# A change to a kernel

A Trainium2 kernel in raw Bass for eight cores. Each change is traced through the code before it is run; then its result is given, and at the end why.

## The inputs

From the reference program:

~~~python
kernel_name = 'mk_sandwich_d1_jaxref_4096_0e8119'
def setup_inputs(seed: int = 0):
    np.random.seed(seed)
    _w = jnp.asarray
    def _L0_attn_setup():
        import jax, jax.numpy as jnp
        import numpy as np
        from jax import lax
        BLOCK_LEN = 128
        NEG_INF = -1000000000.0
        key = jax.random.key(seed)
        ks = jax.random.split(key, 8)
        N, L, Dm = (2, 8192, 4096)
        W, H, dh = (1024, 16, 64)
        s = lambda fan: 1.0 / np.sqrt(fan)
        return {'inputs': jax.random.normal(ks[0], (N, L, Dm), jnp.float32), 'conv_w': jax.random.normal(ks[1], (3, Dm, 3 * W), jnp.float32) * s(3 * Dm), 'conv_b': jnp.zeros((3 * W,), jnp.float32), 'wq': jax.random.normal(ks[2], (W, H, dh), jnp.float32) * s(W), 'bq': jnp.zeros((H, dh), jnp.float32), 'wk': jax.random.normal(ks[3], (W, H, dh), jnp.float32) * s(W), 'bk': jnp.zeros((H, dh), jnp.float32), 'wv': jax.random.normal(ks[4], (W, H, dh), jnp.float32) * s(W), 'bv': jnp.zeros((H, dh), jnp.float32), 'wo': jax.random.normal(ks[5], (H, dh, W), jnp.float32) * s(H * dh), 'bo': jnp.zeros((W,), jnp.float32), 'proj_w': jax.random.normal(ks[6], (W, Dm), jnp.float32) * s(W), 'proj_b': jnp.zeros((Dm,), jnp.float32)}
    _L0_attn_in = _L0_attn_setup()
    def _L0_ffn_setup():
        import jax, jax.numpy as jnp
        import numpy as np
        HID, INT, LAT, NE, K = (4096, 8192, 2048, 8, 2)
        LN_EPS = 1e-05
        def _layernorm(x, gamma, beta):
            mu = jnp.mean(x, axis=-1, keepdims=True)
            var = jnp.var(x, axis=-1, keepdims=True)
            return (x - mu) * jax.lax.rsqrt(var + LN_EPS) * gamma + beta
        key = jax.random.key(seed)
        ks = jax.random.split(key, 8)
        s = lambda d: 1.0 / np.sqrt(d)
        return {'hidden_states': jax.random.normal(ks[0], (4, 2048, HID), jnp.float32), 'gate_w': jax.random.normal(ks[1], (HID, NE), jnp.float32) * s(HID), 'up_w': jax.random.normal(ks[2], (HID, INT), jnp.float32) * s(HID), 'down_w': jax.random.normal(ks[3], (INT, HID), jnp.float32) * s(INT), 'fc1_w': jax.random.normal(ks[4], (HID, LAT), jnp.float32) * s(HID), 'fc2_w': jax.random.normal(ks[5], (LAT, HID), jnp.float32) * s(LAT), 'expert_w': jax.random.normal(ks[6], (LAT, LAT), jnp.float32), 'ln_gamma': jnp.ones((HID,), jnp.float32), 'ln_beta': jnp.zeros((HID,), jnp.float32)}
    _L0_ffn_in = _L0_ffn_setup()
    _d = {
        "L0_attn_inputs": _L0_attn_in["inputs"],
        "L0_attn_conv_w": _L0_attn_in["conv_w"],
        "L0_attn_conv_b": _L0_attn_in["conv_b"],
        "L0_attn_wq": _L0_attn_in["wq"],
        "L0_attn_bq": _L0_attn_in["bq"],
        "L0_attn_wk": _L0_attn_in["wk"],
        "L0_attn_bk": _L0_attn_in["bk"],
        "L0_attn_wv": _L0_attn_in["wv"],
        "L0_attn_bv": _L0_attn_in["bv"],
        "L0_attn_wo": _L0_attn_in["wo"],
        "L0_attn_bo": _L0_attn_in["bo"],
        "L0_attn_proj_w": _L0_attn_in["proj_w"],
        "L0_attn_proj_b": _L0_attn_in["proj_b"],
        "L0_ffn_gate_w": _L0_ffn_in["gate_w"],
        "L0_ffn_up_w": _L0_ffn_in["up_w"],
        "L0_ffn_down_w": _L0_ffn_in["down_w"],
        "L0_ffn_fc1_w": _L0_ffn_in["fc1_w"],
        "L0_ffn_fc2_w": _L0_ffn_in["fc2_w"],
        "L0_ffn_expert_w": _L0_ffn_in["expert_w"],
        "L0_ffn_ln_gamma": _L0_ffn_in["ln_gamma"],
        "L0_ffn_ln_beta": _L0_ffn_in["ln_beta"],
    }
    _x0 = _d["L0_attn_inputs"]
    _d["L0_attn_inputs"] = jax.random.normal(jax.random.fold_in(jax.random.key(seed), 1), (2, 4096, 4096), dtype=_x0.dtype)
    del _x0
    return _d
~~~

## The kernel

This version passes the check below. Parts that the changes do not touch are left out, as marked.

~~~python
import numpy as np
import concourse.bass as bass
import concourse.mybir as mybir
from concourse.bass_utils import run_bass_kernel_spmd
F32 = mybir.dt.float32
BF16 = mybir.dt.bfloat16
U8 = mybir.dt.uint8
AF = mybir.ActivationFunctionType
ALU = mybir.AluOpType
AX = mybir.AxisListType
T = 1024
NT = 8
D = 4096
DC = 32
W3C = 24
WDC = 8
HD = 16
PAIRS = 8
INTC = 64
LATC = 16
NE = 8
EPS = 1e-5
NEG = -1e9
POOL_B = 220928
CO_ID_BF = 0
CO_ID_F32 = 256
CO_MASK = 768
CO_ONES_BF = 1024
CO_STAGE = 1280
CO_ONES_F32 = 1792
# ... lines 31 to 46 stand in the diff
R_QT = 118528
R_KT = 134912
R_O = (151296, 200448)
R_WO = 159488
R_ATTNW = 175872
# ... lines 52 to 86 left out
E_EXP = 32
# ... lines 88 to 91 left out
GF = 7
GU = 32
# ... lines 94 to 107 left out
def fill_units():
    v = [("v", b, hv, "D") for b in range(NT) for hv in range(2)]
    out = [("k", p, 0, "A") for p in range(PAIRS)] + [("q", p, 0, "A") for p in range(PAIRS)]
    out += v[0:8]
    out += [("k", p, 1, "A") for p in range(PAIRS)] + [("q", p, 1, "A") for p in range(PAIRS)]
    out += v[8:16]
    out += [("o", m, 0, "A") for m in range(WDC)] + [("o", m, 1, "A") for m in range(WDC)]
    return out
UNITS = fill_units()
STEP_UNITS = (4, 4, 4, 3, 3, 3, 3, 3, 3, 2, 2, 2, 1, 1, 1, 1)
STEP_FIRST = tuple(16 + sum(STEP_UNITS[:i]) for i in range(NHB + 1))
def done_by(eng, n):
    return sum(1 for x in UNITS[:n] if x[3] == eng)
def unit_at(what, chunk, half):
# ... lines 122 to 130 stand in the diff
    "pj", "pea", "pev", "lx0", "lx1", "sq1", "mv1", "r1", "x2r", "sq2", "mv2", "r2", "t2r",
    "tg", "tga", "tgv", "sp0", "sp1",
    "gwl", "ggm", "gtop", "gdg", "gbm", "gbv",
    "m1", "e1", "fh", "mx", "exv", "st0", "st1", "st2", "st3", "moel",
    "ws0", "ws1", "ws2", "ws3", "ws4", "ws5", "sm", "sw", "scp", "dq", "eu", "hc", "hd", "hl",
    "gbl", "dg", "md", "du", "da", "ds", "cva", "cra", "cvb", "crb", "cok",
    "x2a", "x2b", "x2c", "x2d", "xb", "ffa", "fin", "oa", "ob", "oc", "od",
    "tb", "tw", "tp", "to",
)
class Tally:
    def __init__(self):
        self.v = 0
# ... lines 143 to 153 stand in the diff
    dwv = nc.dram_tensor("wv", [WDC, 128, 1024], F32, kind="ExternalInput").ap()
    dwo = nc.dram_tensor("wo", [PAIRS, 128, 1024], F32, kind="ExternalInput").ap()
    dproj = nc.dram_tensor("projw", [8, 128, D], F32, kind="ExternalInput").ap()
    dgate = nc.dram_tensor("gater", [128, DC, NE], F32, kind="ExternalInput").ap()
    dup = nc.dram_tensor("upw", [INTC, 128, DC, 128], F32, kind="ExternalInput").ap()
    ddown = nc.dram_tensor("downw", [FB, NGR, 128, 2048], F32, kind="ExternalInput").ap()
    dfc1 = nc.dram_tensor("fc1w", [LATC, 128, DC, 128], F32, kind="ExternalInput").ap()
    dexp = nc.dram_tensor("expw", [LATC, 128, LATC, 128], F32, kind="ExternalInput").ap()
    dconvb = nc.dram_tensor("convb", [128, W3C], F32, kind="ExternalInput").ap()
    dbq = nc.dram_tensor("bq", [128, PAIRS], F32, kind="ExternalInput").ap()
    dbk = nc.dram_tensor("bk", [128, PAIRS], F32, kind="ExternalInput").ap()
    dbv = nc.dram_tensor("bv", [1, 1024], F32, kind="ExternalInput").ap()
    dbo = nc.dram_tensor("bo", [128, PAIRS], F32, kind="ExternalInput").ap()
    dprojb = nc.dram_tensor("projb", [128, DC], F32, kind="ExternalInput").ap()
    dgam = nc.dram_tensor("gamma", [1, D], F32, kind="ExternalInput").ap()
    dbet = nc.dram_tensor("beta", [1, D], F32, kind="ExternalInput").ap()
    didb = nc.dram_tensor("id_bf", [128, 128], BF16, kind="ExternalInput").ap()
    didf = nc.dram_tensor("id_f32", [128, 128], F32, kind="ExternalInput").ap()
    dmask = nc.dram_tensor("mask", [128, 128], BF16, kind="ExternalInput").ap()
# ... lines 173 to 177 left out
    def bF(off, cols, parts=128):
        return pool[0:parts, off : off + cols * 4].bitcast(F32)
    def bB(off, cols, parts=128):
        return pool[0:parts, off : off + cols * 2].bitcast(BF16)
    ps8 = nc.alloc_psum_tensor("ps8", [128, 4096], F32).ap()
    ps8b = ps8.bitcast(BF16)
    pbf = [ps8[:, i * 512 : (i + 1) * 512] for i in range(8)]
    pbb = [ps8b[:, i * 1024 : (i + 1) * 1024] for i in range(8)]
    id_bf = bB(CO_ID_BF, 128)
    id_f32 = bF(CO_ID_F32, 128)
    mask = bB(CO_MASK, 128)
# ... lines 189 to 191 left out
    ones_f32 = bF(CO_ONES_F32, 128)
    convbT = bF(CO_STAGE, W3C)
    boT = bF(CO_STAGE + 96, PAIRS)
    bqT = bF(CO_STAGE + 128, PAIRS)
    bkT = bF(CO_STAGE + 160, PAIRS)
    pbT = bF(CO_STAGE + 192, DC)
    pbh = bB(CO_STAGE + 320, DC)
    pbl = bB(CO_STAGE + 384, DC)
    gate_sb = bB(CO_STAGE, DC * NE)
    bv_row = bF(R_BV, 1024, parts=1)
    bvh = bB(R_BV + 4096, 1024, parts=1)
    bvl = bB(R_BV + 6144, 1024, parts=1)
    stats = bF(CO_STATS, 128)
# ... lines 205 to 223 stand in the diff
    wo_sb = bB(R_WO, PAIRS * 1024)
    vh_sb = bB(R_VH, NT * 1024)
    qT = bB(R_QT, PAIRS * 1024)
    kT = bB(R_KT, PAIRS * 1024)
    o_fm = [bB(o, PAIRS * 512) for o in R_O]
    attnW = [bB(R_ATTNW + i * 8192, PAIRS * 512) for i in range(2)]
    proj_sb = [bB(R_PROJ + f * 8192, WDC * 512) for f in range(8)]
# ... lines 231 to 233 left out
    xt = [bF(o, D) for o in R_X]
# ... lines 235 to 265 left out
    cw = [sem[f"cw{s}"] for s in range(N_CONVSL)]
# ... lines 267 to 272 left out
    def slot_free(eng, g):
        if g < E_PAIR:
            eng.wait_ge(sem["m1"], 3 + g // 2)
        elif E_EXP <= g < E_UP:
            eng.wait_ge(sem["mx"], 2 * (g - E_EXP) + 2)
        elif g < E_DOWN:
# ... lines 279 to 283 left out
        else:
            f, gr = (g - E_DOWN) // NGR, (g - E_DOWN) % NGR
            if gr < NGR - 1:
                eng.wait_ge(sem["dg"], f * (NGR - 1) + gr + 1)
# ... lines 288 to 310 stand in the diff
        sy.wait_ge(sem["fm"], len(UNITS))
        sy.dma_start(xt[1], dx[128:256]).then_inc(sem["lx1"], 16)
        for t in range(NT):
            sy.wait_ge(sem["x2r"], t + 1)
            sy.dma_start(dx2sp[t], xt[t % 2]).then_inc(sem[f"sp{t % 2}"], 16)
            if t < NT - 2:
                sy.wait_ge(sem["t2r"], t + 1)
                sy.wait_ge(sem[f"sp{t % 2}"], 16 * (t // 2 + 1))
                sy.dma_start(xt[t % 2], dx[(t + 2) * 128 : (t + 3) * 128]).then_inc(sem[f"lx{t % 2}"], 16)
# ... lines 320 to 356 left out
            sy.dma_start(dout[(4 + t) * 128 : (5 + t) * 128, pc * 2048 : (pc + 1) * 2048],
                         x2f[t][:, pc * 2048 : (pc + 1) * 2048]).then_inc(outd[t], 16)
        sy.wait_ge(outd[0], 64)
        sy.wait_ge(outd[1], 64)
# ... lines 361 to 383 stand in the diff
        po.wait_ge(sem["om"], NHB)
        for f in range(6, 8):
            po.dma_start(proj_sb[f], dproj[f]).then_inc(sem[f"pw{f}"], 16)
        po.wait_ge(sem["fm"], len(UNITS))
        po.wait_ge(sem["fa"], done_by("A", len(UNITS)))
        po.wait_ge(sem["pbr"], 32)
        po.dma_start(gate_sb, dgate.rearrange("p a b -> p (a b)")).then_inc(sem["gwl"], 16)
        for g in range(E_DOWN):
            if g == 3:
                po.wait_ge(sem["pj"], 64)
            if g == 5:
                po.wait_ge(sem["tg"], 32)
            if PREV[g] is not None:
                slot_free(po, PREV[g])
            dst = wslot[slot_of(g)].rearrange("p (a b) -> p a b", a=16)
            if g < E_PAIR:
                src = dfc1[g // 2][:, (g % 2) * 16 : (g % 2) * 16 + 16, :]
            elif g < E_EXP:
                j, (top, kh) = (g - E_PAIR) // 4, ((1, 1), (1, 0), (0, 0), (0, 1))[g % 4]
                src = dfc1[2 + j + GF * top][:, kh * 16 : kh * 16 + 16, :]
            elif g < E_UP:
                src = dexp[g - E_EXP]
            else:
                j, (top, kh) = (g - E_UP) // 4, ((1, 1), (1, 0), (0, 0), (0, 1))[g % 4]
                src = dup[j + GU * top][:, kh * 16 : kh * 16 + 16, :]
            po.dma_start(dst, src).then_inc(ws[slot_of(g)], 16)
        for g in range(E_DOWN, E_END):
            slot_free(po, PREV[g])
            f, gr = (g - E_DOWN) // NGR, (g - E_DOWN) % NGR
            po.dma_start(wslot[slot_of(g)], ddown[f % FB, gr]).then_inc(ws[slot_of(g)], 16)
            if g == E_DOWN + 4:
                po.dma_start(gb_g, dgam.broadcast_to([128, D])).then_inc(sem["gbl"], 16)
                po.dma_start(gb_b, dbet.broadcast_to([128, D])).then_inc(sem["gbl"], 16)
        for c in range(8):
            t, pc = c // 2, c % 2
            xc = x2f[t][:, pc * 2048 : (pc + 1) * 2048]
# ... lines 420 to 430 stand in the diff
            te.wait_ge(sem["fv"], done_by("D", u - 1))
        if what == "v":
            for k in range(WDC):
                te.matmul(bank, c_fm[:, (16 + k) * 1024 + c * 128 : (16 + k) * 1024 + (c + 1) * 128],
                          wv_sb[:, k * 1024 + half * 512 : k * 1024 + half * 512 + 512],
                          start=(k == 0), stop=False)
            te.matmul(bank, ones_bf, bvh[:, half * 512 : half * 512 + 512], start=False, stop=False)
            it = te.matmul(bank, ones_bf, bvl[:, half * 512 : half * 512 + 512], start=False, stop=True)
        elif what == "o":
            for k in range(PAIRS):
                it = te.matmul(bank, wo_sb[:, k * 1024 + c * 128 : k * 1024 + (c + 1) * 128],
                               o_fm[half][:, k * 512 : (k + 1) * 512], start=(k == 0), stop=(k == PAIRS - 1))
        else:
            w_sb, first = (wk_sb, 8) if what == "k" else (wq_sb, 0)
            for k in range(WDC):
                it = te.matmul(bank, w_sb[:, k * 1024 + c * 128 : k * 1024 + (c + 1) * 128],
                               c_fm[:, (first + k) * 1024 + half * 512 : (first + k) * 1024 + half * 512 + 512],
                               start=(k == 0), stop=(k == WDC - 1))
        it.then_inc(sem["fm"], 1)
    def pe_scores(te, i):
        b, par = i // 2, i % 2
# ... lines 452 to 456 left out
        for j in range(8):
# ... lines 458 to 460 left out
            c0 = par * 1024 + (j % 2) * 512 + (j // 2) * 128
            it = te.matmul(ps8[:, c0 : c0 + 128], qT[rows, cols], kT[rows, cols], start=False, stop=(j >= 6))
        it.then_inc(sem["sc"], 1)
    def pe_o_transpose(te, i):
        te.wait_ge(sem["nm"], i + 1)
        for j in range(4):
            it = te.transpose(pbb[5][:, j * 128 : (j + 1) * 128], on[i % 2][:, j * 128 : (j + 1) * 128], id_bf)
        it.then_inc(sem["ot"], 1)
    def pe_t2_group(te, t, g):
# ... lines 470 to 480 left out
        it.then_inc(sem["tg"], 1)
    def pe_gate(te, t):
        h, c0 = t // 4, (t % 4) * 128
# ... lines 484 to 488 left out
        it.then_inc(sem["ggm"], 1)
    def pe_fc1_head(te, p):
        m, h = FC1_HEAD[p]
        for kh in range(2):
# ... lines 493 to 497 left out
        it.then_inc(sem["m1"], 1)
    def pair_bank(j, i):
        return 4 + (7 * j + i) % 4
    def pe_product(te, j, i, w, x):
# ... lines 502 to 504 left out
        it.then_inc(sem["sm"], 1)
    def pe_pair(te, j):
        g = first_granule(j)
        a22, a21, a11, a12 = (wslot[slot_of(g + i)] for i in range(4))
        up = j >= GF
# ... lines 510 to 554 left out
        if up:
# ... lines 556 to 560 left out
        pe_product(te, j, 5, a21, sum6)
        te.wait_ge(sem["sw"], 5 * j + 4)
        te.wait_ge(sem["scp"], 4 * j + 3)
        if j == 0:
            te.wait_ge(sem["fh"], 5)
# ... lines 566 to 611 stand in the diff
                pe_scores(te, i + 1)
            u0, u1 = STEP_FIRST[i], STEP_FIRST[i + 1]
            mid = u0 + (u1 - u0 + 1) // 2
            if i == 10:
                te.wait_ge(sem["wo"], 16)
                te.wait_ge(sem["oe"], 8)
            for u in range(u0, mid):
                pe_unit(te, u)
# ... lines 620 to 624 left out
            for j in range(8):
                it = te.transpose(pbb[4][:, j * 128 : (j + 1) * 128], pexp[par][:, j * 128 : (j + 1) * 128], id_bf)
            it.then_inc(sem["tr"], 1)
# ... lines 628 to 630 left out
            te.wait_ge(sem["fv"], done_by("D", unit_at("v", i // 2, par) + 1))
            if i >= 1:
                te.wait_ge(sem["oe"], i)
            for j in range(8):
                c0 = (i // 2) * 1024 + (8 * par + 2 * (j % 4) + j // 4) * 64
                it = te.matmul(pbf[5][:, j * 64 : (j + 1) * 64], pts[par][:, j * 128 : (j + 1) * 128],
                               vh_sb[:, c0 : c0 + 64], start=True, stop=True)
            it.then_inc(sem["om"], 1)
# ... lines 639 to 644 left out
        for t in range(NT):
            for f in range(8):
# ... lines 647 to 660 left out
                it.then_inc(sem["pj"], 1)
# ... lines 662 to 687 left out
        for m in range(LATC):
            g = E_EXP + m
            loaded(te, g)
            for h in range(2):
# ... lines 692 to 698 left out
                for k in range(LATC):
                    if n == 0 and k == 8:
                        te.wait_ge(sem["dq"], 8 * GF)
                    it = te.matmul(pbf[4 + (n + 1) % 4], wslot[slot_of(g)][:, k * 128 : (k + 1) * 128],
                                   lat[:, k * 1024 + h * 512 : k * 1024 + h * 512 + 512],
                                   start=(k == 0), stop=(k == LATC - 1))
                it.then_inc(sem["mx"], 1)
# ... lines 706 to 708 left out
        for f in range(16):
            ps = f // FB
            for gr in range(NGR):
# ... lines 712 to 719 left out
                for t in range(4):
                    bk = (f % 2) * 4 + t
                    if gr == 0 and f >= 2:
                        te.wait_ge(sem["da"], 4 * (f - 2) + t + 1)
                    for j in range(4):
# ... lines 725 to 729 left out
                        it = te.matmul(pbf[bk], lhs, wslot[slot_of(g)][:, j * 512 : (j + 1) * 512],
                                       start=(k == 0), stop=(k == 79))
                    if gr == NGR - 1:
                        it.then_inc(sem["md"], 1)
                if gr < NGR - 1:
# ... lines 735 to 758 stand in the diff
            se.wait_ge(sem["fm"], u + 1)
            if what == "q":
                se.activation(qT[:, c * 1024 + half * 512 : c * 1024 + half * 512 + 512], bank, AF.Identity,
                              bias=bqT[:, c : c + 1], scale=0.125).then_inc(sem["fa"], 1)
            elif what == "k":
                se.activation(kT[:, c * 1024 + half * 512 : c * 1024 + half * 512 + 512], bank, AF.Identity,
                              bias=bkT[:, c : c + 1], scale=1.0).then_inc(sem["fa"], 1)
            else:
                se.activation(attnW[half][:, c * 512 : (c + 1) * 512], bank, AF.Identity,
                              bias=boT[:, c : c + 1], scale=1.0).then_inc(sem["fa"], 1)
        def exp_heads(i, heads):
            par = i % 2
            for j in heads:
                it = se.activation(pexp[par][:, j * 128 : (j + 1) * 128],
# ... lines 773 to 779 stand in the diff
        exp_heads(0, range(8)).then_inc(sem["ex"], 1)
        for i in range(NHB):
            mine = [u for u in range(STEP_FIRST[i], STEP_FIRST[i + 1]) if UNITS[u][3] == "A"]
            if i + 1 < NHB:
                se.wait_ge(sem["mx8"], i + 2)
# ... lines 785 to 787 left out
            for q in range(4):
                if i + 1 < NHB:
                    it = exp_heads(i + 1, range(2 * q, 2 * q + 2))
                    if q == 3:
                        it.then_inc(sem["ex"], 1)
# ... lines 793 to 800 left out
        def proj_evac(t, f):
            n = t * 8 + f
            se.wait_ge(sem["pj"], n + 1)
            se.activation(at[t][:, f * 512 : (f + 1) * 512], pbf[4 + n % 4], AF.Identity,
                          accum_out=asum[t % 2][:, f : f + 1]).then_inc(sem["pea"], 1)
        def t2_evac(t, g):
            se.wait_ge(sem["tg"], 4 * t + g + 1)
            dst = t2T[t // 4].rearrange("p (k c) -> p k c", k=DC)[:, g * 8 : g * 8 + 8,
                                                                (t % 4) * 128 : (t % 4) * 128 + 128]
            se.activation(dst, pbb[g % 2].rearrange("p (a b) -> p a b", a=8), AF.Identity).then_inc(sem["tga"], 1)
        def tile_rstd(t, col, ready, done):
            st = lnst[t % 2]
            se.wait_ge(sem[ready], t + 1)
            se.activation(st[:, col + 1 : col + 2], st[:, col : col + 1], AF.Ln, bias=EPS, scale=1.0).then_inc(
                sem["ach"], 1)
            se.wait_ge(sem["ach"], ach.up())
            se.activation(st[:, col + 1 : col + 2], st[:, col + 1 : col + 2], AF.Exp, bias=0.0,
                          scale=-0.5).then_inc(sem[done], 1)
        for t in range(NT + 2):
            v, w = t - 1, t - 2
            if 0 <= v < NT:
                se.wait_ge(sem["pev"], 5 * v + 5)
                se.wait_ge(sem["pea"], 3 * v + 3)
                src = at[v] if v < 4 else at[v].rearrange("p (k c) -> p k c", k=DC)
                se.activation(junk_sq(v), src, AF.Square, accum_out=lnst[v % 2][:, 0:1]).then_inc(sem["sq1"], 1)
# ... lines 826 to 836 left out
            if 0 <= v < NT:
                se.wait_ge(sem["x2r"], v + 1)
                se.activation(at[v], xt[v % 2], AF.Square, accum_out=lnst[v % 2][:, 8:9]).then_inc(sem["sq2"], 1)
                tile_rstd(v, 10, "mv2", "r2")
        def copy_out(j, i, dst):
            se.wait_ge(sem["sm"], 7 * j + i + 1)
            se.activation(dst, pbf[pair_bank(j, i)], AF.Identity).then_inc(sem["scp"], 1)
        def square_relu(j, i, dst):
            bank = pbf[pair_bank(j, i)]
            se.activation(bank, bank, AF.Relu).then_inc(sem["ach"], 1)
            se.wait_ge(sem["ach"], ach.up())
            se.activation(dst, bank, AF.Square).then_inc(sem["eu"], 1)
        se.wait_ge(sem["t2r"], NT)
# ... lines 850 to 876 left out
        def evac_stats(f):
            ps, fb = f // FB, f % FB
            for t in range(4):
                bk = (f % 2) * 4 + t
                se.wait_ge(sem["du"], 4 * f + t + 1)
                se.activation(pbf[bk], pbf[bk], AF.Identity, accum_out=part[:, 0, t, fb : fb + 1]).then_inc(
                    sem["ach"], 1)
                se.wait_ge(sem["ach"], ach.up())
                se.activation(pbf[bk], pbf[bk], AF.Square, accum_out=part[:, 1, t, fb : fb + 1]).then_inc(
                    sem["ach"], 1)
                se.wait_ge(sem["ach"], ach.up())
                se.activation(pbf[bk], ut[ps][t][:, fb * 512 : (fb + 1) * 512], AF.Square,
                              accum_out=part[:, 3, t, fb : fb + 1]).then_inc(sem["da"], 1)
        def coef_rstd(ps):
            se.wait_ge(sem["cva"], ps + 1)
            se.activation(cf[2], cf[1], AF.Ln, bias=EPS, scale=1.0).then_inc(sem["ach"], 1)
            se.wait_ge(sem["ach"], ach.up())
            se.activation(cf[2], cf[2], AF.Exp, bias=0.0, scale=-0.5).then_inc(sem["cra"], 1)
            se.wait_ge(sem["cvb"], ps + 1)
            se.activation(cf[4], cf[3], AF.Ln, bias=EPS, scale=1.0).then_inc(sem["ach"], 1)
            se.wait_ge(sem["ach"], ach.up())
            se.activation(cf[4], cf[4], AF.Exp, bias=0.0, scale=-0.5).then_inc(sem["crb"], 1)
# ... lines 899 to 901 left out
        for f in range(8, 16):
            if f < 12:
# ... lines 904 to 906 left out
                se.activation(x2f[t % 2], x2f[t % 2], AF.Identity, bias=cf[7][:, t : t + 1], scale=1.0).then_inc(
# ... lines 908 to 911 left out
        for c in range(8):
            t, pc = c // 2, c % 2
            if c >= 2:
                se.wait_ge(sem["tp"], c - 1)
            se.activation(wtail[c % 2], gb_g[:, pc * 2048 : (pc + 1) * 2048], AF.Identity,
# ... lines 917 to 964 stand in the diff
            ve.tensor_copy(vh_sb[:, b * 1024 + hv * 512 : b * 1024 + hv * 512 + 512],
                           pbf[6 + u % 2]).then_inc(sem["fv"], 1)
        def row_max(i):
            par = i % 2
            ve.wait_ge(sem["sc"], i + 1)
            ve.reduce_max(negm[par], ps8[:, par * 1024 : par * 1024 + 1024].rearrange("p (h c) -> p h c", h=8),
                          axis=AX.X, negate=True).then_inc(sem["mx8"], 1)
        def o_evac(i):
            b, hf = i // 2, i // 8
            ve.wait_ge(sem["ot"], i + 1)
            dst = o_fm[hf].rearrange("p (k c) -> p k c", k=PAIRS)
            ve.tensor_copy(dst[:, 4 * (i % 2) : 4 * (i % 2) + 4, (b % 4) * 128 : (b % 4) * 128 + 128],
                           pbb[5].rearrange("p (a c) -> p a c", a=8)[:, 0:4]).then_inc(sem["oe"], 1)
        row_max(0)
        for i in range(NHB):
            par = i % 2
# ... lines 981 to 992 left out
            ve.tensor_copy(pts[par], pbb[4]).then_inc(sem["pt"], 1)
# ... lines 994 to 997 left out
            ve.reciprocal(linv[par], lsum[par]).then_inc(sem["rl"], 1)
            ve.wait_ge(sem["rl"], i + 1)
            ve.wait_ge(sem["om"], i + 1)
            ve.tensor_tensor(on[par].rearrange("p (h e) -> p h e", h=8),
                             pbf[5].rearrange("p (h e) -> p h e", h=8),
                             linv[par].unsqueeze(2).broadcast_to([128, 8, 64]), ALU.mult).then_inc(sem["nm"], 1)
        o_evac(NHB - 1)
        def proj_evac(t, f):
            n = t * 8 + f
            ve.wait_ge(sem["pj"], n + 1)
            ve.tensor_scalar(at[t][:, f * 512 : (f + 1) * 512], pbf[4 + n % 4], 1.0, 0.0, ALU.mult, ALU.add,
                             accum_out=asum[t % 2][:, f : f + 1]).then_inc(sem["pev"], 1)
        def t2_evac(t, g):
# ... lines 1011 to 1013 left out
            ve.tensor_copy(dst, pbb[g % 2].rearrange("p (a b) -> p a b", a=8)).then_inc(sem["tgv"], 1)
        for t in range(NT + 2):
# ... lines 1016 to 1024 left out
            if 0 <= v < NT:
# ... lines 1026 to 1028 left out
                ve.reduce_sum(st[:, 5:6], asum[v % 2], axis=AX.X).then_inc(sem["vch"], 1)
                ve.wait_ge(sem["vch"], vch.up())
                ve.tensor_scalar(st[:, 1:2], st[:, 5:6], 1.0 / D, None, ALU.mult).then_inc(sem["vch"], 1)
                ve.wait_ge(sem["vch"], vch.up())
                ve.tensor_tensor(st[:, 6:7], st[:, 1:2], st[:, 1:2], ALU.mult).then_inc(sem["vch"], 1)
                ve.wait_ge(sem["vch"], vch.up())
# ... lines 1035 to 1041 left out
                                        ALU.mult).then_inc(sem["vch"], 1)
# ... lines 1043 to 1054 left out
                ve.wait_ge(sem["vch"], vch.v)
                ve.tensor_scalar(st[:, 9:10], st[:, 7:8], 1.0 / D, None, ALU.mult).then_inc(sem["vch"], 1)
                ve.wait_ge(sem["vch"], vch.up())
                ve.tensor_tensor(st[:, 6:7], st[:, 9:10], st[:, 9:10], ALU.mult).then_inc(sem["vch"], 1)
                ve.wait_ge(sem["vch"], vch.up())
# ... lines 1060 to 1141 left out
        ve.tensor_copy(logi, pbf[2][:, 0 : NT * NE]).then_inc(sem["vch"], 1)
        ve.wait_ge(sem["vch"], vch.up())
        for t in range(NT):
            it = ve.max(top8[:, t * NE : (t + 1) * NE], logi[:, t * NE : (t + 1) * NE])
        it.then_inc(sem["vch"], 1)
        ve.wait_ge(sem["vch"], vch.up())
        top3 = top8.rearrange("p (t e) -> p t e", t=NT)
        ve.tensor_tensor(rw8.unsqueeze(2), top3[:, :, 0:1], top3[:, :, 1:2], ALU.add).then_inc(sem["vch"], 1)
        ve.wait_ge(sem["vch"], vch.up())
# ... lines 1151 to 1184 left out
            ins.then_inc(sem["vch"], 1)
            ve.wait_ge(sem["vch"], vch.up())
# ... lines 1187 to 1213 left out
        def coefs(ps):
# ... lines 1215 to 1241 left out
            ve.tensor_tensor(cf[7], cf[7], shift[:, 4 * ps : 4 * ps + 4], ALU.add).then_inc(sem["cok"], 1)
# ... lines 1243 to 1247 left out
        for f in range(8, 16):
            if f < 12:
# ... lines 1250 to 1254 left out
                ve.scalar_tensor_tensor(x2, gb_b, cf[4][:, t : t + 1], x2, ALU.mult, ALU.add).then_inc(
# ... lines 1256 to 1258 left out
        for c in range(9):
            if c < 8:
# ... lines 1261 to 1264 left out
                ve.scalar_tensor_tensor(x2f[t][:, cs], gb_b[:, cs], cf[4][:, t : t + 1], x2f[t][:, cs],
                                        ALU.mult, ALU.add).then_inc(sem["tb"], 1)
            if c >= 1:
# ... lines 1268 to 1270 left out
                ve.scalar_tensor_tensor(x2f[t][:, cs], ut[1][t][:, cs], cf[5][:, t : t + 1], x2f[t][:, cs],
                                        ALU.mult, ALU.add).then_inc(sem["to"], 1)
# ... lines 1273 to 1278 left out
def prep_weights(inp):
    w = {}
    cw = np.asarray(inp["L0_attn_conv_w"])
# ... lines 1282 to 1293 left out
    w["downw"] = np.ascontiguousarray(
        np.concatenate([np.asarray(inp["L0_ffn_down_w"]), np.asarray(inp["L0_ffn_fc2_w"])], axis=0)
        .reshape(NGR, 4, 128, FB, 512).transpose(3, 0, 2, 1, 4).reshape(FB, NGR, 128, 2048))
    w["fc1w"] = np.ascontiguousarray(
        np.asarray(inp["L0_ffn_fc1_w"]).reshape(DC, 128, LATC, 128).transpose(2, 1, 0, 3))
    w["expw"] = np.ascontiguousarray(
        np.asarray(inp["L0_ffn_expert_w"]).reshape(LATC, 128, LATC, 128).transpose(2, 1, 0, 3))
    w["convb"] = np.ascontiguousarray(np.asarray(inp["L0_attn_conv_b"]).reshape(W3C, 128).T)
    w["bq"] = np.ascontiguousarray(np.asarray(inp["L0_attn_bq"]).reshape(PAIRS, 128).T)
    w["bk"] = np.ascontiguousarray(np.asarray(inp["L0_attn_bk"]).reshape(PAIRS, 128).T)
    w["bv"] = np.ascontiguousarray(np.asarray(inp["L0_attn_bv"]).reshape(1, 1024))
    w["bo"] = np.ascontiguousarray(np.asarray(inp["L0_attn_bo"]).reshape(PAIRS, 128).T)
    w["projb"] = np.ascontiguousarray(np.asarray(inp["L0_attn_proj_b"]).reshape(128, DC))
# ... lines 1307 to 1312 stand in the diff
    w["mask"] = np.where(tril, np.float32(0.0), np.float32(NEG)).astype(ml_dtypes.bfloat16)
    return w
def core_in_map(inp, w, core):
# ... lines 1316 to 1328 stand in the diff
    w = prep_weights(inputs)
    nc = build()
    in_maps = [core_in_map(inputs, w, c) for c in range(8)]
    res = run_bass_kernel_spmd(nc, in_maps, core_ids=list(range(8)))
    out = np.concatenate([res.results[c]["out"] for c in range(8)], axis=0)
    return out.reshape(2, 4096, D)
~~~

## The check

Each version is built for the chip and then run in the instruction-level simulator with its race detector on. The run must end, and the outputs must be finite and agree with the reference within bounds. A version can fail by a data race, a semaphore race, a deadlock, NaN or inf, wrong values, a read of memory that it has not written, or a refusal by the build. The simulator fills memory that was never written with NaN and refuses most reads of bytes that still belong to an earlier tile.

## Change 1, to the kernel above

~~~diff
--- before.py
+++ after.py
@@ -31,16 +31,23 @@
 CO_STATS = 2304
 CO_SMALL = 3072
 F_JUNK = 768
-R_T1T = 3712
+R_FORMS = (3840, 36608, 118528, 151296)
 R_CFM = 69376
 RA_XIN = (69376, 85760)
 RA_T1S = (102144, 110336)
-R_CONVSL = 118528
-N_CONVSL = 5
-RA_TRASH = 159488
-R_WQ = 159488
-R_WK = 175872
+R_CONVSL = 184064
+N_CONVSL = 6
+R_CSUM = 208640
+R_CW2 = 212736
+R_CB = 216832
+R_CC = 218880
+R_TMAT = 216832
+R_WK = 3840
+R_WQ = 20224
 R_BV = 192256
+TP = 62
+NTILE = 9
+NPH = 2 * W3C
 R_PROJ = 3840
 R_WV = 36608
 R_VH = 52992
@@ -122,9 +129,9 @@
     return [x[0:3] for x in UNITS].index((what, chunk, half))
 SEMS = (
     "cst", "cstv", "vch", "ach", "ones",
-    "ax0", "ax1", "asq", "av", "ar", "an", "atr", "atc",
-    "cw0", "cw1", "cw2", "cw3", "cw4", "cm", "cev",
-    "wq", "wk", "wv", "wo",
+    "ax0", "ax1", "an", "atr", "atc",
+    "cw0", "cw1", "cw2", "cw3", "cw4", "cw5", "cp", "cwv", "ccb", "cev", "bvl",
+    "wq", "wk", "wk2", "wv", "wo",
     "fm", "fa", "fv",
     "sc", "mx8", "ex", "tr", "pt", "rl", "om", "nm", "ot", "oe",
     "pw0", "pw1", "pw2", "pw3", "pw4", "pw5", "pw6", "pw7", "pbt", "pbr",
@@ -143,11 +150,20 @@
     def up(self):
         self.v += 1
         return self.v
+def transform():
+    t = np.zeros((128, 4, TP), np.float32)
+    for j in range(TP):
+        t[2 * j, 0, j], t[2 * j + 2, 0, j] = 1.0, -1.0
+        t[2 * j + 1, 1, j], t[2 * j + 2, 1, j] = 0.5, 0.5
+        t[2 * j + 2, 2, j], t[2 * j + 1, 2, j] = 0.5, -0.5
+        t[2 * j + 3, 3, j], t[2 * j + 1, 3, j] = 1.0, -1.0
+    return t.reshape(128, 4 * TP)
 def build():
     nc = bass.Bass("TRN2", target_bir_lowering=False, dynamic_dma_scratch_size=DMA_RING)
     sem = {n: nc.alloc_semaphore(name=n) for n in SEMS}
-    dx = nc.dram_tensor("x", [T, D], F32, kind="ExternalInput").ap()
-    dxh = nc.dram_tensor("xhalo", [2, D], F32, kind="ExternalInput").ap()
+    dxp = nc.dram_tensor("xpad", [T + 4, D], F32, kind="ExternalInput").ap()
+    dx = dxp[1 : T + 1]
+    dtm = nc.dram_tensor("tmat", [128, 4 * TP], BF16, kind="ExternalInput").ap()
     dwconv = nc.dram_tensor("wconv", [W3C, 3, 128, DC, 128], F32, kind="ExternalInput").ap()
     dwq = nc.dram_tensor("wq", [WDC, 128, 1024], F32, kind="ExternalInput").ap()
     dwk = nc.dram_tensor("wk", [WDC, 128, 1024], F32, kind="ExternalInput").ap()
@@ -205,19 +221,26 @@
     small = bF(CO_SMALL, 112)
     eps_col = bF(CO_SMALL + 448, 1)
     nc.const_aps.register(F32, EPS, eps_col)
-    s_sum, s_sq, s_mu, s_var, s_r = (stats[:, i : i + 1] for i in range(5))
+    s_bn = stats[:, 0:48].rearrange("p (a b) -> p a b", a=8)
+    s_mv = stats[:, 48:50]
+    s_r = stats[:, 50:51]
     negm = [stats[:, 16 + 8 * i : 24 + 8 * i] for i in range(2)]
     lsum = [stats[:, 32 + 8 * i : 40 + 8 * i] for i in range(2)]
     linv = [stats[:, 48 + 8 * i : 56 + 8 * i] for i in range(2)]
     asum = [stats[:, 64 + 8 * i : 72 + 8 * i] for i in range(2)]
     lnst = [stats[:, 80 + 16 * i : 96 + 16 * i] for i in range(2)]
-    t1T = bB(R_T1T, DC * 1026)
-    t1T3 = t1T.rearrange("p (k c) -> p k c", k=DC)
-    trashA = bF(RA_TRASH, D)
     xin = [bF(o, D) for o in RA_XIN]
     t1s = [bB(o, D) for o in RA_T1S]
+    tmat = bB(R_TMAT, 4 * TP).rearrange("p (f c) -> p f c", f=4)
     c_fm = bB(R_CFM, W3C * 1024)
-    conv_sl = [bB(R_CONVSL + s * 8192, DC * 128) for s in range(N_CONVSL)]
+    forms = [bB(o, DC * 512) for o in R_FORMS]
+    forms12 = bB(R_FORMS[0], 2 * DC * 512).rearrange("p (f k c) -> p f k c", f=2, k=DC)
+    forms34 = bB(R_FORMS[2], 2 * DC * 512).rearrange("p (f k c) -> p f k c", f=2, k=DC)
+    conv_sl = [bB(R_CONVSL + s * 4096, 2048) for s in range(N_CONVSL)]
+    csum02 = bB(R_CSUM, 2048)
+    cw2 = bB(R_CW2, 2048)
+    c_b = bF(R_CB, 512)
+    c_c = bF(R_CC, 512)
     wq_sb = bB(R_WQ, WDC * 1024)
     wk_sb = bB(R_WK, WDC * 1024)
     wv_sb = bB(R_WV, WDC * 1024)
@@ -288,23 +311,15 @@
             else:
                 eng.wait_ge(sem["md"], 4 * f + 4)
     def sp_program(sy):
-        sy.dma_start(id_bf, didb).then_inc(sem["cst"], 16)
-        sy.dma_start(id_f32, didf).then_inc(sem["cst"], 16)
-        sy.dma_start(mask, dmask).then_inc(sem["cst"], 16)
-        sy.dma_start(bv_row, dbv).then_inc(sem["cst"], 16)
-        sy.dma_start(convbT, dconvb).then_inc(sem["cst"], 16)
-        sy.dma_start(boT, dbo).then_inc(sem["cst"], 16)
-        sy.dma_start(pbT, dprojb).then_inc(sem["cst"], 16)
-        sy.dma_start(bqT, dbq).then_inc(sem["cst"], 16)
-        sy.dma_start(bkT, dbk).then_inc(sem["cst"], 16)
-        for t in range(NT):
+        for t in range(NTILE):
             if t >= 2:
                 sy.wait_ge(sem["an"], t - 1)
-            sy.dma_start(xin[t % 2], dx[t * 128 : (t + 1) * 128]).then_inc(sem[f"ax{t % 2}"], 16)
-        sy.wait_ge(sem["cstv"], 4)
-        sy.dma_start(xin[0][0:2], dxh).then_inc(sem["ax0"], 16)
+            r0 = 2 * TP * t if t < NTILE - 1 else T + 4 - 128
+            sy.dma_start(xin[t % 2], dxp[r0 : r0 + 128]).then_inc(sem[f"ax{t % 2}"], 16)
+        sy.wait_ge(sem["cp"], 4 * NPH)
+        sy.dma_start(bv_row, dbv).then_inc(sem["bvl"], 16)
         sy.wait_ge(sem["om"], NHB)
-        sy.wait_ge(sem["cstv"], 4)
+        sy.wait_ge(sem["cstv"], 2)
         sy.dma_start(pbrow[0:1].rearrange("o (p c) -> o p c", p=128), pbh).then_inc(sem["pbr"], 16)
         sy.dma_start(pbrow[1:2].rearrange("o (p c) -> o p c", p=128), pbl).then_inc(sem["pbr"], 16)
         sy.dma_start(xt[0], dx[0:128]).then_inc(sem["lx0"], 16)
@@ -361,23 +376,32 @@
         sy.wait_ge(outd[2], 32)
         sy.wait_ge(outd[3], 32)
     def pool_program(po):
-        for g in range(W3C * 3):
-            s = g % N_CONVSL
-            if g >= N_CONVSL:
-                po.wait_ge(sem["cm"], 2 * ((g - N_CONVSL) // 3) + 2)
-            po.dma_start(conv_sl[s], dwconv[g // 3, g % 3].rearrange("p a b -> p (a b)")).then_inc(cw[s], 16)
+        for n in range(3 * NPH):
+            p, i = n // 3, n % 3
+            if n == 0:
+                po.wait_ge(sem["ax0"], 48)
+            if n >= N_CONVSL:
+                q = p - 2
+                po.wait_ge(sem["cp"], 4 * q + (1, 3, 4)[i])
+                if i == 0:
+                    po.wait_ge(sem["cwv"], 3 * q + 1)
+            po.dma_start(conv_sl[n % N_CONVSL].rearrange("p (a b) -> p a b", a=16),
+                         dwconv[p // 2, i][:, (p % 2) * 16 : (p % 2) * 16 + 16, :]).then_inc(cw[n % N_CONVSL], 16)
+        po.wait_ge(sem["cp"], 4 * NPH - 3)
+        wk3 = wk_sb.rearrange("p (k c) -> p k c", k=WDC)
+        po.dma_start(wk3[:, :, 0:512], dwk.rearrange("k p c -> p k c")[:, :, 0:512]).then_inc(sem["wk"], 16)
+        po.dma_start(wk3[:, :, 512:1024], dwk.rearrange("k p c -> p k c")[:, :, 512:1024]).then_inc(sem["wk2"], 16)
         po.dma_start(wq_sb.rearrange("p (k c) -> p k c", k=WDC), dwq.rearrange("k p c -> p k c")).then_inc(
             sem["wq"], 16)
-        po.dma_start(wk_sb.rearrange("p (k c) -> p k c", k=WDC), dwk.rearrange("k p c -> p k c")).then_inc(
-            sem["wk"], 16)
-        po.wait_ge(sem["cm"], 48)
+        po.wait_ge(sem["cp"], 4 * NPH - 2)
         po.dma_start(wv_sb.rearrange("p (k c) -> p k c", k=WDC), dwv.rearrange("k p c -> p k c")).then_inc(
             sem["wv"], 16)
+        po.wait_ge(sem["cp"], 4 * NPH)
+        po.dma_start(wo_sb.rearrange("p (k c) -> p k c", k=PAIRS), dwo.rearrange("k p c -> p k c")).then_inc(
+            sem["wo"], 16)
+        po.wait_ge(sem["fm"], unit_at("q", 7, 1) + 1)
         for f in range(4):
             po.dma_start(proj_sb[f], dproj[f]).then_inc(sem[f"pw{f}"], 16)
-        po.wait_ge(sem["fm"], unit_at("q", 7, 1) + 1)
-        po.dma_start(wo_sb.rearrange("p (k c) -> p k c", k=PAIRS), dwo.rearrange("k p c -> p k c")).then_inc(
-            sem["wo"], 16)
         po.wait_ge(sem["fm"], unit_at("v", 7, 1) + 1)
         for f in range(4, 6):
             po.dma_start(proj_sb[f], dproj[f]).then_inc(sem[f"pw{f}"], 16)
@@ -420,11 +444,13 @@
             po.wait_ge(sem["tw"], c + 1)
             po.wait_ge(sem["tb"], c + 1)
             po.tensor_tensor(xc, xc, wtail[c % 2], ALU.add).then_inc(sem["tp"], 1)
+    def conv_bank(m, q):
+        return 4 * ((m + 1) % 2) + q
     def pe_unit(te, u):
         what, c, half, _ = UNITS[u]
         bank = pbf[6 + u % 2]
         if u < 2:
-            te.wait_ge(sem["cev"], 48)
+            te.wait_ge(sem["cev"], W3C - 1)
         elif UNITS[u - 2][3] == "A":
             te.wait_ge(sem["fa"], done_by("A", u - 1))
         else:
@@ -566,46 +592,51 @@
         pe_product(te, j, 6, a12, sum7)
     def pe_program(te):
         te.wait_ge(sem["cst"], 144)
-        for t in range(NT + 1):
+        for t in range(NTILE):
             te.wait_ge(sem["an"], t + 1)
-            for g in range(8):
-                n = 8 * t + g
-                if n >= 2:
-                    te.wait_ge(sem["atc"], n - 1)
-                for j in range(4):
-                    ch = g * 4 + j
-                    it = te.transpose(pbb[4 + g % 2][:, j * 128 : (j + 1) * 128],
-                                      t1s[t % 2][:, ch * 128 : (ch + 1) * 128], id_bf)
+            c0 = 0 if t < NTILE - 1 else 46
+            for g in range(4):
+                n = 4 * t + g
+                if n >= 4:
+                    te.wait_ge(sem["atc"], 2 * (n - 3))
+                for j in range(8):
+                    ch = g * 8 + j
+                    dst = ps8b[:, g * 2048 + j * 256 : g * 2048 + j * 256 + 4 * TP].rearrange("p (f c) -> p f c", f=4)
+                    it = te.matmul(dst[:, :, c0:TP], t1s[t % 2][:, ch * 128 : (ch + 1) * 128], tmat[:, :, c0:TP],
+                                   start=True, stop=True)
                 it.then_inc(sem["atr"], 1)
-        te.wait_ge(sem["atc"], 72)
-        for m in range(W3C):
-            for half in range(2):
-                n = 2 * m + half
-                bk = n % 4
-                if n >= 4:
-                    te.wait_ge(sem["cev"], n - 3)
-                for dw in range(3):
-                    g = m * 3 + dw
-                    if half == 0:
-                        te.wait_ge(cw[g % N_CONVSL], 16 * (g // N_CONVSL + 1))
-                    sl = conv_sl[g % N_CONVSL]
-                    base = half * 512 + dw
-                    for k in range(DC):
-                        it = te.matmul(pbf[bk], sl[:, k * 128 : (k + 1) * 128],
-                                       t1T[:, k * 1026 + base : k * 1026 + base + 512],
-                                       start=(dw == 0 and k == 0), stop=(dw == 2 and k == DC - 1))
-                it.then_inc(sem["cm"], 1)
-        te.wait_ge(sem["cev"], 48)
-        te.wait_ge(sem["cstv"], 4)
+        te.wait_ge(sem["atc"], 8 * NTILE)
+        for p in range(NPH):
+            m, kh = p // 2, p % 2
+            for q in range(4):
+                if kh == 0 and m >= 2:
+                    te.wait_ge(sem["cev"], m - 1)
+                if q == 0:
+                    te.wait_ge(cw[3 * p % N_CONVSL], 16 * (3 * p // N_CONVSL + 1))
+                elif q < 3:
+                    te.wait_ge(sem["cwv"], 3 * p + q + 1)
+                w = (conv_sl[3 * p % N_CONVSL], cw2, conv_sl[(3 * p + 1) % N_CONVSL],
+                     conv_sl[(3 * p + 2) % N_CONVSL])[q]
+                for j in range(16):
+                    k = kh * 16 + j
+                    it = te.matmul(pbf[conv_bank(m, q)], w[:, j * 128 : (j + 1) * 128],
+                                   forms[q][:, k * 512 : (k + 1) * 512], start=(k == 0), stop=(k == DC - 1))
+                it.then_inc(sem["cp"], 1)
+        te.wait_ge(sem["cstv"], 2)
         te.wait_ge(sem["ones"], 2)
         te.wait_ge(sem["wk"], 16)
-        for u in range(8):
+        for u in range(4):
+            pe_unit(te, u)
+        te.wait_ge(sem["wk2"], 16)
+        for u in range(4, 8):
             pe_unit(te, u)
         te.wait_ge(sem["wq"], 16)
         for u in range(8, 16):
             pe_unit(te, u)
         pe_scores(te, 0)
         te.wait_ge(sem["wv"], 16)
+        te.wait_ge(sem["cev"], W3C)
+        te.wait_ge(sem["cstv"], 3)
         for i in range(NHB):
             par = i % 2
             if i + 1 < NHB:
@@ -735,24 +766,36 @@
                     it.then_inc(sem["dg"], 1)
     def act_program(se):
         ach = Tally()
-        def rstd(var_sem, var_count, done_sem):
-            se.wait_ge(sem[var_sem], var_count)
-            se.activation(s_r, s_var, AF.Ln, bias=EPS, scale=1.0).then_inc(sem["ach"], 1)
-            se.wait_ge(sem["ach"], ach.up())
-            se.activation(s_r, s_r, AF.Exp, bias=0.0, scale=-0.5).then_inc(sem[done_sem], 1)
+        se.dma_start(id_bf, didb).then_inc(sem["cst"], 16)
+        se.dma_start(tmat, dtm.rearrange("p (f c) -> p f c", f=4)).then_inc(sem["cst"], 16)
+        se.dma_start(id_f32, didf).then_inc(sem["cst"], 16)
+        se.dma_start(mask, dmask).then_inc(sem["cst"], 16)
+        se.dma_start(convbT, dconvb).then_inc(sem["cst"], 16)
+        se.dma_start(boT, dbo).then_inc(sem["cst"], 16)
+        se.dma_start(pbT, dprojb).then_inc(sem["cst"], 16)
+        se.dma_start(bqT, dbq).then_inc(sem["cst"], 16)
+        se.dma_start(bkT, dbk).then_inc(sem["cst"], 16)
         se.wait_ge(sem["cstv"], 1)
-        for t in range(NT + 1):
-            se.wait_ge(sem[f"ax{t % 2}"], 16 * (t // 2 + 1))
-            if t >= 2:
-                se.wait_ge(sem["atr"], 8 * (t - 1))
-            se.activation(t1s[t % 2], xin[t % 2], AF.Square, accum_out=s_sq).then_inc(sem["asq"], 1)
-            rstd("av", t + 1, "ar")
+        for t in range(NTILE):
+            c0 = 0 if t < NTILE - 1 else 46
+            p0 = TP * t + c0 if t < NTILE - 1 else 512 - TP + c0
+            for g in range(4):
+                n = 4 * t + g
+                se.wait_ge(sem["atr"], n + 1)
+                src = ps8b[:, g * 2048 : (g + 1) * 2048].rearrange("p (k c) -> p k c", k=8)[:, :, 0 : 4 * TP]
+                src = src.rearrange("p k (f c) -> p f k c", f=4)
+                for dst, f in ((forms12, 0), (forms34, 2)):
+                    se.activation(dst[:, :, g * 8 : g * 8 + 8, p0 : p0 + TP - c0], src[:, f : f + 2, :, c0:TP],
+                                  AF.Identity).then_inc(sem["atc"], 1)
         se.wait_ge(sem["cst"], 144)
-        for n in range(48):
-            m, half = n // 2, n % 2
-            se.wait_ge(sem["cm"], n + 1)
-            se.activation(c_fm[:, m * 1024 + half * 512 : m * 1024 + half * 512 + 512], pbf[n % 4],
-                          AF.Identity, bias=convbT[:, m : m + 1], scale=1.0).then_inc(sem["cev"], 1)
+        for m in range(W3C):
+            se.wait_ge(sem["cp"], 8 * m + 6)
+            if m >= 1:
+                se.wait_ge(sem["cev"], m)
+            se.activation(c_b, pbf[conv_bank(m, 1)], AF.Identity, bias=convbT[:, m : m + 1],
+                          scale=1.0).then_inc(sem["ccb"], 1)
+            se.wait_ge(sem["cp"], 8 * m + 7)
+            se.activation(c_c, pbf[conv_bank(m, 2)], AF.Identity).then_inc(sem["ccb"], 1)
         def evac_unit(u):
             what, c, half, _ = UNITS[u]
             bank = pbf[6 + u % 2]
@@ -773,7 +816,7 @@
                                    ps8[:, par * 1024 + j * 128 : par * 1024 + (j + 1) * 128], AF.Exp,
                                    bias=negm[par][:, j : j + 1], scale=1.0, accum_out=lsum[par][:, j : j + 1])
             return it
-        se.wait_ge(sem["cstv"], 4)
+        se.wait_ge(sem["cstv"], 2)
         for u in range(16):
             evac_unit(u)
         se.wait_ge(sem["mx8"], 1)
@@ -917,48 +960,62 @@
                           bias=cf[7][:, t : t + 1], scale=cf[6][:, t : t + 1]).then_inc(sem["tw"], 1)
     def dve_program(ve):
         vch = Tally()
-        def mean_var(sq_sem, sq_count, done_sem):
-            ve.wait_ge(sem["vch"], vch.v)
-            ve.tensor_scalar(s_mu, s_sum, 1.0 / D, None, ALU.mult).then_inc(sem["vch"], 1)
-            ve.wait_ge(sem["vch"], vch.up())
-            ve.tensor_tensor(s_var, s_mu, s_mu, ALU.mult).then_inc(sem["vch"], 1)
-            ve.wait_ge(sem["vch"], vch.up())
-            ve.wait_ge(sem[sq_sem], sq_count)
-            ve.tensor_scalar(s_var, s_sq, 1.0 / D, s_var, ALU.mult, ALU.subtract).then_inc(sem[done_sem], 1)
         ve.memset(eps_col, EPS).then_inc(sem["cstv"], 1)
         ve.memset(ones_f32, 1.0).then_inc(sem["ones"], 1)
         ve.memset(ones2, 1.0).then_inc(sem["ones"], 1)
+        for t in range(NTILE):
+            par = t % 2
+            ve.wait_ge(sem[f"ax{par}"], 16 * (t // 2 + 1))
+            for i in range(8):
+                it = ve.bn_stats(s_bn[:, i], xin[par][:, i * 512 : (i + 1) * 512])
+            it.then_inc(sem["vch"], 1)
+            ve.wait_ge(sem["vch"], vch.up())
+            ve.bn_aggr(s_mv, s_bn).then_inc(sem["vch"], 1)
+            ve.wait_ge(sem["vch"], vch.up())
+            ve.tensor_scalar(s_r, s_mv[:, 1:2], EPS, -0.5, ALU.add, ALU.pow).then_inc(sem["vch"], 1)
+            ve.wait_ge(sem["vch"], vch.up())
+            if t >= 2:
+                ve.wait_ge(sem["atr"], 4 * (t - 1))
+            ve.tensor_scalar(t1s[par], xin[par], s_mv[:, 0:1], s_r, ALU.subtract, ALU.mult).then_inc(sem["an"], 1)
+        def conv_weights(p):
+            g0, g1, g2 = (conv_sl[(3 * p + i) % N_CONVSL] for i in range(3))
+            for i in range(3):
+                n = 3 * p + i
+                ve.wait_ge(cw[n % N_CONVSL], 16 * (n // N_CONVSL + 1))
+            ve.tensor_tensor(csum02, g0, g2, ALU.add).then_inc(sem["cwv"], 1)
+            ve.wait_ge(sem["cwv"], 3 * p + 1)
+            if p >= 1:
+                ve.wait_ge(sem["cp"], 4 * p - 2)
+            ve.tensor_tensor(cw2, csum02, g1, ALU.add).then_inc(sem["cwv"], 1)
+            ve.tensor_tensor(g1, csum02, g1, ALU.subtract).then_inc(sem["cwv"], 1)
+            ve.wait_ge(sem["cwv"], 3 * p + 3)
+        def conv_out(m):
+            y = c_fm[:, m * 1024 : (m + 1) * 1024].rearrange("p (c two) -> p two c", two=2)
+            ba, bd = pbf[conv_bank(m, 0)], pbf[conv_bank(m, 3)]
+            ve.wait_ge(sem["cp"], 8 * m + 8)
+            ve.wait_ge(sem["ccb"], 2 * m + 2)
+            ve.tensor_tensor(ba, ba, c_b, ALU.add).then_inc(sem["vch"], 1)
+            ve.tensor_tensor(bd, bd, c_b, ALU.add).then_inc(sem["vch"], 1)
+            ve.wait_ge(sem["vch"], vch.up())
+            ve.tensor_tensor(y[:, 0], ba, c_c, ALU.add).then_inc(sem["vch"], 1)
+            ve.wait_ge(sem["vch"], vch.up())
+            vch.up()
+            ve.tensor_tensor(y[:, 1], bd, c_c, ALU.subtract).then_inc(sem["cev"], 1)
+        conv_weights(0)
         ve.wait_ge(sem["cst"], 144)
-        ve.tensor_copy(bvh, bv_row).then_inc(sem["vch"], 1)
-        ve.wait_ge(sem["vch"], vch.up())
-        ve.tensor_tensor(bvl, bv_row, bvh, ALU.subtract).then_inc(sem["cstv"], 1)
         ve.tensor_copy(pbh, pbT).then_inc(sem["vch"], 1)
         ve.wait_ge(sem["vch"], vch.up())
         ve.tensor_scalar(bqT, bqT, 0.125, None, ALU.mult)
         ve.tensor_tensor(pbl, pbT, pbh, ALU.subtract).then_inc(sem["cstv"], 1)
-        for t in range(NT + 1):
-            par = t % 2
-            if t == NT:
-                ve.wait_ge(sem["an"], t)
-                ve.memset(xin[par], 0.0).then_inc(sem["cstv"], 1)
-            ve.wait_ge(sem[f"ax{par}"], 16 * (t // 2 + 1))
-            ve.tensor_scalar(trashA, xin[par], 1.0, 0.0, ALU.mult, ALU.add, accum_out=s_sum).then_inc(
-                sem["vch"], 1)
-            vch.up()
-            mean_var("asq", t + 1, "av")
-            ve.wait_ge(sem["ar"], t + 1)
-            ve.tensor_scalar(t1s[par], xin[par], s_mu, s_r, ALU.subtract, ALU.mult).then_inc(sem["an"], 1)
-            for g in range(8):
-                n = 8 * t + g
-                ve.wait_ge(sem["atr"], n + 1)
-                src3 = pbb[4 + g % 2].rearrange("p (a b) -> p a b", a=8)
-                if t < NT:
-                    ve.tensor_copy(t1T3[:, g * 4 : g * 4 + 4, 1 + t * 128 : 1 + (t + 1) * 128],
-                                   src3[:, 0:4]).then_inc(sem["atc"], 1)
-                else:
-                    ve.tensor_copy(t1T3[:, g * 4 : g * 4 + 4, 0:1], src3[:, 0:4, 0:1])
-                    ve.tensor_copy(t1T3[:, g * 4 : g * 4 + 4, 1025:1026],
-                                   src3[:, 0:4, 1:2]).then_inc(sem["atc"], 1)
+        for p in range(1, NPH):
+            conv_weights(p)
+            if p >= 2 and p % 2 == 0:
+                conv_out(p // 2 - 1)
+        conv_out(W3C - 1)
+        ve.wait_ge(sem["bvl"], 16)
+        ve.tensor_copy(bvh, bv_row).then_inc(sem["vch"], 1)
+        ve.wait_ge(sem["vch"], vch.up())
+        ve.tensor_tensor(bvl, bv_row, bvh, ALU.subtract).then_inc(sem["cstv"], 1)
         def evac_v(u):
             _, b, hv, _ = UNITS[u]
             ve.wait_ge(sem["fm"], u + 1)
@@ -1307,6 +1364,7 @@
     w["gamma"] = np.ascontiguousarray(np.asarray(inp["L0_ffn_ln_gamma"]).reshape(1, D))
     w["beta"] = np.ascontiguousarray(np.asarray(inp["L0_ffn_ln_beta"]).reshape(1, D))
     import ml_dtypes
+    w["tmat"] = transform().astype(ml_dtypes.bfloat16)
     w["id_bf"] = np.eye(128, dtype=ml_dtypes.bfloat16)
     w["id_f32"] = np.eye(128, dtype=np.float32)
     tril = np.tril(np.ones((128, 128), bool))
@@ -1316,13 +1374,10 @@
     x_full = np.asarray(inp["L0_attn_inputs"])
     n, part = core // 4, core % 4
     s0 = part * 1024
-    x = np.ascontiguousarray(x_full[n, s0 : s0 + 1024])
-    halo = np.zeros((2, D), np.float32)
-    if s0 > 0:
-        halo[0] = x_full[n, s0 - 1]
-    if s0 + T < 4096:
-        halo[1] = x_full[n, s0 + T]
-    m = {"x": x, "xhalo": halo}
+    x = np.zeros((T + 4, D), np.float32)
+    lo, hi = max(s0 - 1, 0), min(s0 + T + 1, 4096)
+    x[lo - s0 + 1 : hi - s0 + 1] = x_full[n, lo:hi]
+    m = {"xpad": x}
     m.update(w)
     return m
 def kernel(**inputs):
~~~

### Trace

1. Hunks in order.
- Constants: R_FORMS at 3840, 36608, 118528, 151296; conv slots at 184064 (six of 4096 bytes); CSUM, CW2, CB, CC; tmat overlays CB; wk/wq move to 3840/20224.
- SEMS: cp, cwv, ccb, cw5, wk2, bvl added; cm, asq, av, ar removed.
- transform(), xpad of 1028 rows, tmat input.
- Views: s_bn, s_mv, forms, conv_sl, csum02, cw2, c_b, c_c.
- SP: nine tiles of x; bv loaded late. Pool: conv granules, wk halves, wq, wv, wo, proj.
- PE: conv_bank; pe_unit waits cev 23; transform matmuls; four products per phase; a later cev 24 wait.
- ACT: constant DMAs, form evacuation, c_b/c_c. DVE: bn_stats norm, conv_weights, conv_out, late bv split.
- Host: tmat and padded x.

2. Space. Forms 0 and 1 cover 3840..69376, c_fm 69376..118528, forms 2 and 3 118528..184064, slots ..208640, csum ..212736, cw2 ..216832, c_b ..218880, c_c ..220928. That equals POOL_B = 220928, so it fits exactly. xin (69376..102144) and t1s (102144..118528) lie inside c_fm, whose first write needs cp 8, after every transform on PE.

3. Algebra. Forms are d0-d2, (d1+d2)/2, (d2-d1)/2, d3-d1; weights are g0, g0+g1+g2, g0-g1+g2, g2. Then y0 = A+B+C and y1 = B-C+D. conv_out writes `ba + c_b + c_c` and `bd + c_b - c_c`, with the bias once in c_b, so both carry it. The two agree.

4. Tiling. t=0: rows 0..127, pairs 0..61, highest row used 2*61+3 = 125. t=4: r0=496, p0=248. t=8: r0=900, c0=46, p0=512-62+46=496, first pair 450+46=496. Columns 0..511 are all covered. Padded zero rows normalise to zero with EPS under the power, hence finite.

5. Does the transform respect its banks? Group g owns banks 2g and 2g+1; eight outputs of 496 bytes sit at 512-byte spacing. At n=4 PE waits atc 2, both reads of group 0. At n=20 it waits 34; at n=35, 64. Conv starts at atc 72 = 8*9. t1s at t=2 waits atr 4, tile 0's groups; xin at t=2 waits an 1. These close.

6. Is the transform matmul operand legal? `dst = ps8b[...]` is bf16, written by a plain `te.matmul`. The Trainium skill's PSUM page gives fp32 output on trn2 for matmuls other than transposes, so this is a genuine question of refusal. Each output has start and stop both true, so nothing accumulates in low precision. No printed builder check decides it; it remains a risk for H. A narrow-write warning there concerns VectorE and ScalarE, and their writes into PSUM here are fp32.

7. Conv granules. n=6 (p=2, i=0, q=0) waits cp 1 and cwv 1: PE's g0 product and DVE's g0 read are over. n=7 waits cp 3, the product with the modified g1. n=8 waits cp 4. Last, n=143: q=45, cp 184. The cw sems count 16 per refill; DVE waits all three granules, and PE's q=2 wait on cwv 3p+3 carries g2 to q=3. cw2 is overwritten after cp 4p-2, the q=1 product of p-1. csum02 is protected by the closing cwv 3p+3 wait.

8. Could the conv pipeline lock? PE at p=4 (m=2) needs cev 1; DVE at its p=2 finishes weights(2), then conv_out(0), needing cp 8, which PE reaches at p=1. ACT m=1 needs cev 1, already available. The last trip, conv_out(23), needs cp 192 and ccb 48. ACT supplies ccb 48 after cev 23. No cycle is present. vch: three increments and three up() calls per conv_out.

9. Overlays after conv. wk/wq replace forms[0] after cp 189 = 4*47+1; wv replaces forms[1] after 190; wo sits in forms[3] after 192. proj 0..3 cover wk/wq after unit q(7,1). bv at 192256 covers slots 2 and 3 exactly, after cp 192. c_b over tmat: ACT waits cp 6, later in PE order than every tmat read. Closed.

10. The weakened waits. `te.wait_ge(sem["cev"], W3C - 1)` lets units begin while conv_out(23) is outstanding. Units use banks 6 and 7. conv_bank(22, q) = 4..7 is released by cev 23, while conv_bank(23, q) = 4*(24%2)+q = 0..3. Units k and q read c_fm chunks 8..15 and 0..7, ready by cev 23. That part holds.

11. What about scores? PE order is units 0..15, `pe_scores(te, 0)`, then wv, then `te.wait_ge(sem["cev"], W3C)`. pe_scores(0) writes c0 = 0..1023, that is banks 0 and 1. conv_out(23) has DVE read and write `ba` in bank 0, which cev 24 covers. Is there another path from DVE's last conv_out to pe_scores(0)?
- The cstv 2 wait: met by the eps memset and pbl, both before conv_out(0).
- ones 2: early memsets. wk, wk2, wq: Pool DMAs released by cp 189.
- fa: ACT evacuations, after ACT's m=23 copies. These order ACT's reading of bank 1. ACT's last cev wait is 23, followed by cp 191 and cstv 2, so nothing carries cev 24.
- bvl and cstv 3 follow conv_out(23), but PE waits for cstv 3 only after the scores.

12. Lines 452 to 456 of pe_scores are left out. They are unaltered by the diff, and the earlier program had all cev increments done before unit 0. On the printed lines nothing orders `ve.tensor_tensor(ba, ba, c_b, ...)` and the y0 read of ba with PE's score writes in bank 0. In time, sixteen units usually put the scores well after DVE's four short operations; that distance is timing, not an order. The Trainium skill says engines synchronise only by semaphores and that PE and VectorE on one bank and quadrant must be guarded.

13. Remaining places. v units come after cev 24 and cstv 3, so c_fm 16..23 and bvh/bvl are ready. DVE row_max(0) comes after its own conv_out(23) and rewrites stats itself. bqT is scaled before the cstv 2 increment on the same engine. Unit bank 6 for u=0 follows m=22's evacuation.

14. Weighing. The algebra, space and pipeline hold. Two concerns stand out: the bf16 output of a plain matmul, which a build check would meet first but which no printed check refuses, and the unordered bank 0 access between conv_out(23) and pe_scores(0), which follows from the printed waits on every schedule as a missing order. The forecast is that the race detector reports PSUM bank 0.

Verdict before the run: it fails with a data race (chance of passing: 22 in 100).

### Result

The version was refused by the build.

~~~text
AssertionError: matmul output must be fp32 out.dtype=bfloat16
  line 1385, in kernel: nc = build()
  line 1332, in build: pe_program(nc.tensor)
  line 605, in pe_program: it = te.matmul(dst[:, :, c0:TP], t1s[t % 2][:, ch * 128 : (ch + 1) * 128], tmat[:, :, c0:TP],
~~~

## Why change 1 failed

Another version passed the same check. Against the failing version (the hunks that bear on the fault; 2 others are left out):

~~~diff
--- before.py
+++ after.py
@@ -597,11 +597,12 @@
             c0 = 0 if t < NTILE - 1 else 46
             for g in range(4):
                 n = 4 * t + g
-                if n >= 4:
-                    te.wait_ge(sem["atc"], 2 * (n - 3))
+                if n >= 2:
+                    te.wait_ge(sem["atc"], 2 * (n - 1))
                 for j in range(8):
                     ch = g * 8 + j
-                    dst = ps8b[:, g * 2048 + j * 256 : g * 2048 + j * 256 + 4 * TP].rearrange("p (f c) -> p f c", f=4)
+                    b0 = (g % 2) * 2048 + j * 256
+                    dst = ps8[:, b0 : b0 + 4 * TP].rearrange("p (f c) -> p f c", f=4)
                     it = te.matmul(dst[:, :, c0:TP], t1s[t % 2][:, ch * 128 : (ch + 1) * 128], tmat[:, :, c0:TP],
                                    start=True, stop=True)
                 it.then_inc(sem["atr"], 1)
@@ -633,9 +634,9 @@
         te.wait_ge(sem["wq"], 16)
         for u in range(8, 16):
             pe_unit(te, u)
+        te.wait_ge(sem["cev"], W3C)
         pe_scores(te, 0)
         te.wait_ge(sem["wv"], 16)
-        te.wait_ge(sem["cev"], W3C)
         te.wait_ge(sem["cstv"], 3)
         for i in range(NHB):
             par = i % 2
@@ -776,17 +777,26 @@
         se.dma_start(bqT, dbq).then_inc(sem["cst"], 16)
         se.dma_start(bkT, dbk).then_inc(sem["cst"], 16)
         se.wait_ge(sem["cstv"], 1)
+        def rstd(t):
+            se.wait_ge(sem["av"], t + 1)
+            se.activation(s_r, s_mv[:, 1:2], AF.Ln, bias=EPS, scale=1.0).then_inc(sem["ach"], 1)
+            se.wait_ge(sem["ach"], ach.up())
+            se.activation(s_r, s_r, AF.Exp, bias=0.0, scale=-0.5).then_inc(sem["ar"], 1)
+        rstd(0)
         for t in range(NTILE):
             c0 = 0 if t < NTILE - 1 else 46
             p0 = TP * t + c0 if t < NTILE - 1 else 512 - TP + c0
             for g in range(4):
                 n = 4 * t + g
                 se.wait_ge(sem["atr"], n + 1)
-                src = ps8b[:, g * 2048 : (g + 1) * 2048].rearrange("p (k c) -> p k c", k=8)[:, :, 0 : 4 * TP]
+                b0 = (g % 2) * 2048
+                src = ps8[:, b0 : b0 + 2048].rearrange("p (k c) -> p k c", k=8)[:, :, 0 : 4 * TP]
                 src = src.rearrange("p k (f c) -> p f k c", f=4)
                 for dst, f in ((forms12, 0), (forms34, 2)):
                     se.activation(dst[:, :, g * 8 : g * 8 + 8, p0 : p0 + TP - c0], src[:, f : f + 2, :, c0:TP],
                                   AF.Identity).then_inc(sem["atc"], 1)
+                if g == 2 and t + 1 < NTILE:
+                    rstd(t + 1)
         se.wait_ge(sem["cst"], 144)
         for m in range(W3C):
             se.wait_ge(sem["cp"], 8 * m + 6)
~~~

The build stops at PE's transform product. Its destination was `dst = ps8b[:, g * 2048 + j * 256 : ...]`, and `ps8b = ps8.bitcast(BF16)`, so a plain `te.matmul` was given a bfloat16 output. The rule, as the message states it, is "matmul output must be fp32"; the Trainium skill's PSUM page says the same for trn2, with transposes as the exception. The replaced code used `te.transpose` into `pbb`, so bf16 was allowed there; the change kept the bf16 view and swapped the instruction.

The repair writes `dst = ps8[:, b0 : b0 + 4 * TP]`, an fp32 view, and ACT reads `ps8` likewise. This cures the fault. Sizes follow: 4 * 62 = 248 fp32 values are 992 bytes, eight at 1024-byte spacing fill 8 KiB, four banks. So only two groups fit in the eight banks, which gives `b0 = (g % 2) * 2048` and PE's `te.wait_ge(sem["atc"], 2 * (n - 1))` from n = 2.

On a chip. The build refuses this version, so no program exists and nothing reaches a chip.

The trace in hindsight. Step 6 found the place, cited the PSUM page's fp32 rule and then left it as a risk because "No printed builder check decides it"; step 14 repeated this as "no printed check refuses". It assumed that a rule on a skill page needs a printed check before it decides. `ps8b = ps8.bitcast(BF16)` beside `te.matmul(dst` showed the breach, and step 14 itself put the build ahead of any race, so a refusal by the build, not the race that step 14 forecast, should have led.

Step 5 counted the bf16 layout correctly, 496 bytes at 512-byte spacing and two banks a group, but that layout is open only to an output the rule forbids.

Steps 11 and 12 named a second fault: `pe_scores(te, 0)` issued before `te.wait_ge(sem["cev"], W3C)`, with no printed wait that orders it after `conv_out(23)` on bank 0. No run reached it (not run). The passing version does not have it: the cev wait now stands before the scores.

To carry over. When a change turns a `te.transpose` into a `te.matmul`, check the dtype of the PSUM view it writes: on trn2 a matmul other than a transpose must write fp32, so a bf16 view kept from the transpose is refused, and the fp32 view doubles the bytes and alters the bank rotation.
